# A change to a kernel

A Trainium2 kernel in raw Bass. Each change is traced through the code before it is run; then its result is given, and at the end why.

## The inputs

From the reference program:

~~~python
kernel_name = 'mk_xattn_ffn_d1_seqx_r4_735e3a'
~~~

The reference program's inputs, by name, type and shape:

~~~text
x: float32 [64, 128, 256]
ctx_1024: float32 [64, 128, 256]
mask_Bx1x1xS2_if1: int32 [64, 1, 1, 128]
L0_xattn_Wv: float32 [256, 256]
L0_xattn_bv: float32 [256]
L0_xattn_Wk: float32 [256, 256]
L0_xattn_bk: float32 [256]
L0_xattn_Wq: float32 [256, 256]
L0_xattn_bq: float32 [256]
L0_xattn_Wo: float32 [256, 256]
L0_xattn_bo: float32 [256]
L0_ffn_W1: float32 [256, 1024]
L0_ffn_b1: float32 [1024]
L0_ffn_W2: float32 [1024, 256]
L0_ffn_b2: float32 [256]
~~~

## The kernel

This version passes the check below.

~~~python
import numpy as np
import concourse.bass as bass
from concourse import mybir
from contextlib import ExitStack
B, S, E, HEADS, F = 64, 128, 256, 16, 1024
D = E // HEADS
P = 128
GB = 2
T = GB * S
GROUPS = B // GB
KT = E // P
FT = F // P
HH = P // D
QUADS = HEADS // 4
EPS = 1e-5
MASKED = float(np.float32(-1e20))
SCORE_SCALE = 1.0 / float(np.sqrt(D))
PAIRS = ((0, 0), (0, 1), (1, 0), (0, 2), (1, 1), (2, 0))
ROWS_PRODUCTS = len(PAIRS) * D
ROWS_MASK = ROWS_PRODUCTS + 3
ROWS_MAX = ROWS_MASK + 3
PAIR_OF_ONES = float(np.array([0x3F803F80], np.uint32).view(np.float32)[0])
def stage_lags():
    return {"N": 0, "A": 1, "B": 2, "C": 3, "G": 4, "F": 5}
LAG = stage_lags()
class Step:
    def __init__(self, pair, k, in_loop):
        self.pair, self.k, self.in_loop = pair, k, in_loop
    def has(self, stage):
        return self.in_loop or 0 <= self.k - LAG[stage] < GROUPS
    def before(self):
        return Step(self.pair, self.k - 1, self.in_loop)
    def parity(self, stage):
        return (self.k - LAG[stage]) % 2
    def group(self, stage):
        return self.pair * 2 + (self.k - LAG[stage])
    def count(self, stage, per, done):
        return self.pair * (2 * per) + (per * (self.k - LAG[stage]) + done)
    def count_alternate(self, stage, per, done):
        return self.pair * per + (per * ((self.k - LAG[stage]) // 2) + done)
def split3(value):
    parts, rest = [], np.float32(value)
    for _ in range(3):
        bits = np.array(rest, np.float32).view(np.uint32).astype(np.uint64)
        bits = ((bits + 0x7FFF + ((bits >> 16) & 1)) & 0xFFFF0000).astype(np.uint32)
        part = bits.view(np.float32)
        parts.append(float(part))
        rest = np.float32(rest - part)
    return parts
def build(nc, x, ctx_t, mask, wq, wk, wv, wo, w1, w2, bq, bk, bv, bo, b1, b2, out):
    fp32, f32r, bf16, i32 = mybir.dt.float32, mybir.dt.float32r, mybir.dt.bfloat16, mybir.dt.int32
    ALU, ACT, AX = mybir.AluOpType, mybir.ActivationFunctionType, mybir.AxisListType
    x_g = x.rearrange("(g j) p e -> g p j e", j=GB)
    out_g = out.rearrange("(g j) p e -> g p j e", j=GB)
    mask_g = mask.rearrange("(g j) a b k -> g (a b) (j k)", j=GB)
    ctx = ExitStack()
    with ctx:
        def sb(name, shape, dt=fp32):
            return ctx.enter_context(nc.sbuf_tensor(name, shape, dt))
        def sem(name):
            return ctx.enter_context(nc.semaphore(name))
        w_cols = {"wq": KT * E, "wk": KT * E, "wv": KT * E, "wo": KT * E, "w1": KT * F, "w2": FT * E}
        w_at = {n: sum(list(w_cols.values())[:i]) for i, n in enumerate(w_cols)}
        w_raw = sb("w_raw", [P, sum(w_cols.values())])
        w_hi = {n: sb(f"{n}_hi", [P, c], f32r) for n, c in w_cols.items()}
        w_lo = {n: sb(f"{n}_lo", [P, c], f32r) for n, c in w_cols.items()}
        bq_col, bk_col, b1_col = sb("bq_col", [P, KT]), sb("bk_col", [P, KT]), sb("b1_col", [P, FT])
        bv_row, bo_row, b2_row = sb("bv_row", [P, 1, E]), sb("bo_row", [P, 1, E]), sb("b2_row", [P, 1, E])
        ident = sb("ident", [P, P])
        ident_bf = sb("ident_bf", [P, P], bf16)
        minus_half = sb("minus_half", [P, GB])
        x_in = [sb(f"x_in{i}", [P, GB, E]) for i in range(2)]
        n_stats, n_mv = sb("n_stats", [P, GB, 6]), sb("n_mv", [P, GB, 2])
        n_var, n_rstd = sb("n_var", [P, GB]), sb("n_rstd", [P, GB])
        xn = sb("xn", [P, GB, E])
        ctx_in = [sb(f"ctx_in{i}", [P, KT, T]) for i in range(2)]
        mask_in = [sb(f"mask_in{i}", [P, T], i32) for i in range(2)]
        keep = sb("keep", [P, T])
        mask_parts, masked_part = sb("mask_parts", [3, T], bf16), sb("masked_part", [3, 1])
        ctx_hi, ctx_lo = sb("ctx_hi", [P, KT, T], f32r), sb("ctx_lo", [P, KT, T], f32r)
        xnT_hi, xnT_lo = sb("xnT_hi", [P, KT, T], f32r), sb("xnT_lo", [P, KT, T], f32r)
        q_rest, k_rest = sb("q_rest", [P, KT, T]), sb("k_rest", [P, KT, T])
        q_parts, k_parts = sb("q_parts", [P, 3, KT, T], bf16), sb("k_parts", [P, 3, KT, T], bf16)
        q_rows = [sb(f"q_rows{i}", [P, HEADS, T], bf16) for i in range(2)]
        k_rows = [sb(f"k_rows{i}", [P, HEADS, T], bf16) for i in range(2)]
        v_ones = [sb(f"v_ones{i}", [P, GB, HEADS, D, 2]) for i in range(2)]
        minus_max, max_rest = sb("minus_max", [P, HEADS]), sb("max_rest", [P, HEADS])
        max_parts = sb("max_parts", [P, 3, HEADS], bf16)
        max_rows = sb("max_rows", [3 * HEADS, S], bf16)
        probs = sb("probs", [P, HEADS, S])
        attn_raw = sb("attn_raw", [P, QUADS, T])
        numer, denom = sb("numer", [P, KT, T]), sb("denom", [P, KT, T])
        attn_hi, attn_lo = sb("attn_hi", [P, KT, T], f32r), sb("attn_lo", [P, KT, T], f32r)
        x_res, x2 = sb("x_res", [P, GB, E]), sb("x2", [P, GB, E])
        x2_bias = [sb(f"x2_bias{i}", [P, GB, E]) for i in range(2)]
        c_stats, c_mv = sb("c_stats", [P, GB, 6]), sb("c_mv", [P, GB, 2])
        c_var, c_rstd = sb("c_var", [P, GB]), sb("c_rstd", [P, GB])
        x2n = sb("x2n", [P, GB, E])
        x2T_hi, x2T_lo = sb("x2T_hi", [P, KT, T], f32r), sb("x2T_lo", [P, KT, T], f32r)
        hid = [sb(f"hid{i}", [P, 2, T]) for i in range(3)]
        hid_hi, hid_lo = sb("hid_hi", [P, FT, T], f32r), sb("hid_lo", [P, FT, T], f32r)
        scores = [ctx.enter_context(nc.psum_tensor(f"scores{i}", [P, HEADS // 2, S], fp32)) for i in range(2)]
        attn_ps = ctx.enter_context(nc.psum_tensor("attn_ps", [P, QUADS, S], fp32))
        bank = {n: ctx.enter_context(nc.psum_tensor(f"bank_{n}", [P, 2, T], fp32)) for n in "ABC"}
        max_ps = attn_ps[:, :, :].rearrange("p a b -> p (a b)").bitcast(bf16)[0:3 * HEADS, 0:S]
        w_loaded = {n: sem(f"{n}_loaded") for n in w_cols}
        consts_loaded, w_split_hi, w_split = sem("consts_loaded"), sem("w_split_hi"), sem("w_split")
        ident_zeroed, consts_set, masked_set = sem("ident_zeroed"), sem("consts_set"), sem("masked_set")
        q_rows_set, k_rows_set, v_ones_set = sem("q_rows_set"), sem("k_rows_set"), sem("v_ones_set")
        x_loaded, ctx_loaded = [sem("x_loaded0"), sem("x_loaded1")], [sem("ctx_loaded0"), sem("ctx_loaded1")]
        mask_loaded = [sem("mask_loaded0"), sem("mask_loaded1")]
        res_loaded, out_stored = sem("res_loaded"), [sem("out_stored0"), sem("out_stored1")]
        n_bn, n_ag, n_var_done, n_pow = sem("n_bn"), sem("n_ag"), sem("n_var_done"), sem("n_pow")
        xn_done, xnT_mm, xnT_hi_done, xnT_lo_done = sem("xn_done"), sem("xnT_mm"), sem("xnT_hi_done"), sem("xnT_lo_done")
        keep_done, mask_parts_done = sem("keep_done"), sem("mask_parts_done")
        ctx_hi_done, ctx_lo_done = sem("ctx_hi_done"), sem("ctx_lo_done")
        q_mm, k_mm, v_mm = sem("q_mm"), sem("k_mm"), sem("v_mm")
        q_out, k_out, q_hi_done, k_hi_done = sem("q_out"), sem("k_out"), sem("q_hi_done"), sem("k_hi_done")
        q_split, k_split, v_done = sem("q_split"), sem("k_split"), sem("v_done")
        q_rows_in, k_rows_in = [sem("q_rows_in0"), sem("q_rows_in1")], [sem("k_rows_in0"), sem("k_rows_in1")]
        scores_mm, max_done, max_split, maxT_mm, max_rows_done = sem("scores_mm"), sem("max_done"), sem("max_split"), sem("maxT_mm"), sem("max_rows_done")
        max_rows_in, shifted_mm, probs_done, attn_mm, attn_out = sem("max_rows_in"), sem("shifted_mm"), sem("probs_done"), sem("attn_mm"), sem("attn_out")
        packed = sem("packed")
        recip_done, attn_norm, attn_split, o_mm = sem("recip_done"), sem("attn_norm"), sem("attn_split"), sem("o_mm")
        res_bias, x2_done, x2_bias_done = sem("res_bias"), sem("x2_done"), sem("x2_bias_done")
        c_bn, c_ag, c_var_done, c_pow = sem("c_bn"), sem("c_ag"), sem("c_var_done"), sem("c_pow")
        x2n_done, x2T_mm, x2T_hi_done, x2T_lo_done = sem("x2n_done"), sem("x2T_mm"), sem("x2T_hi_done"), sem("x2T_lo_done")
        hid_mm, hid_out, hid_hi_done, hid_lo_done = sem("hid_mm"), sem("hid_out"), sem("hid_hi_done"), sem("hid_lo_done")
        f_mm, y_done = sem("f_mm"), sem("y_done")
        act_passed, sp_passed, pool_passed, dve_passed, pe_passed = sem("act_passed"), sem("sp_passed"), sem("pool_passed"), sem("dve_passed"), sem("pe_passed")
        def alone(eng, passed, semaphore, value):
            if isinstance(value, int):
                if value > 0:
                    eng.wait_ge(semaphore, value)
            else:
                eng.wait_ge(semaphore, value)
                eng.sem_inc(passed, 1)
        FILLS = [("xnT", "A", "C", xnT_lo_done, 1), ("q", "A", "B", q_out, 1), ("x2T", "G", "A", x2T_lo_done, 1),
                 ("k", "A", "C", k_out, 1), ("h0", "G", "B", hid_out, 4), ("h1", "G", "C", hid_out, 4),
                 ("h2", "G", "A", hid_out, 4), ("h3", "G", "B", hid_out, 4), ("v", "A", "C", v_done, 1),
                 ("f", "G", "A", y_done, 1), ("o", "C", "B", x2_done, 1)]
        BANK_OF = {name: bank[b] for name, _, b, _, _ in FILLS}
        def bank_free(eng, st, name):
            names = [f[0] for f in FILLS]
            me = FILLS[names.index(name)]
            here = [(st, f) for f in FILLS[:names.index(name)] if f[2] == me[2] and st.has(f[1])]
            prev, back = st, []
            while not here and not back:
                prev = prev.before()
                if not prev.in_loop and prev.k < 0:
                    return
                back = [(prev, f) for f in FILLS if f[2] == me[2] and prev.has(f[1])]
            at, f = (here or back)[-1]
            done = 1 if f[4] == 1 else int(f[0][1:]) + 1
            eng.wait_ge(f[3], at.count(f[1], f[4], done))
        def over_steps(eng, run_step):
            first = LAG["F"] + (GROUPS - LAG["F"]) % 2
            for k in range(first):
                run_step(Step(0, k, False))
            with eng.Fori(0, (GROUPS - first) // 2) as pair:
                run_step(Step(pair, first, True))
                run_step(Step(pair, first + 1, True))
            for k in range(GROUPS, GROUPS + LAG["F"]):
                run_step(Step(0, k, False))
        block = ctx.enter_context(nc.Block())
        @block.sync
        def _(sp):
            def load_weights(*names):
                for n in names:
                    w = {"wq": wq, "wk": wk, "wv": wv, "wo": wo, "w1": w1, "w2": w2}[n]
                    sp.dma_start(w_raw[:, w_at[n]:w_at[n] + w_cols[n]], w).then_inc(w_loaded[n], 16)
            def load_group(st):
                group, par = st.group("N"), st.parity("N")
                if st.in_loop or st.k > 1:
                    alone(sp, sp_passed, xn_done, st.count("A", GB, 0))
                    alone(sp, sp_passed, ctx_lo_done, st.count("A", 1, 0))
                    alone(sp, sp_passed, keep_done, st.count("A", 1, 0))
                    alone(sp, sp_passed, mask_parts_done, st.count("A", 1, 0))
                sp.dma_start(x_in[par][:, :, :], x_g[group]).then_inc(x_loaded[par], 16)
                if st.k == 0:
                    load_weights("wq", "wk")
                sp.dma_start(ctx_in[par][:, :, :], ctx_t[group]).then_inc(ctx_loaded[par], 16)
                sp.dma_start(mask_in[par][:, :], mask_g[group].to_broadcast((P, T))).then_inc(mask_loaded[par], 16)
            load_group(Step(0, 0, False))
            for t, v in ((bq_col, bq), (bk_col, bk), (b1_col, b1)):
                sp.dma_start(t[:, :], v).then_inc(consts_loaded, 16)
            for t, v in ((bv_row, bv), (bo_row, bo), (b2_row, b2)):
                sp.dma_start(t[:, 0, :], v.to_broadcast((P, E))).then_inc(consts_loaded, 16)
            load_weights("wv", "wo")
            def run_step(st):
                if st.has("N") and (st.in_loop or st.k > 0):
                    load_group(st)
                if st.k == 1:
                    load_weights("w1", "w2")
                if st.has("C"):
                    alone(sp, sp_passed, x2_done, st.count("C", 1, 0))
                    sp.dma_start(x_res[:, :, :], x_g[st.group("C")]).then_inc(res_loaded, 16)
                    alone(sp, sp_passed, attn_out, st.count("C", GB, GB))
                    alone(sp, sp_passed, attn_split, st.count("C", 2, 0))
                    for half, dst in ((0, numer), (1, denom)):
                        sp.dma_start(dst[:, :, :], attn_raw[half::2, :, :]).then_inc(packed, 16)
                if st.has("F"):
                    alone(sp, sp_passed, y_done, st.count("F", 1, 1))
                    sp.dma_start(out_g[st.group("F")], x2_bias[st.parity("F")][:, :, :]).then_inc(out_stored[st.parity("F")], 16)
                if st.has("A"):
                    par = st.parity("A")
                    if st.in_loop or st.k > LAG["A"] + 1:
                        alone(sp, sp_passed, shifted_mm, st.count("B", 2 * GB, 0))
                    alone(sp, sp_passed, mask_parts_done, st.count("A", 1, 1))
                    if st.k == LAG["A"]:
                        sp.wait_ge(k_rows_set, 2)
                        sp.wait_ge(q_rows_set, 2)
                    sp.dma_start(k_rows[par][ROWS_PRODUCTS:ROWS_MASK, :, :],
                                 mask_parts[:, :].unsqueeze(1).to_broadcast((3, HEADS, T))).then_inc(k_rows_in[par], 16)
                    for which, rows, parts, rows_in, hi_done, split in (
                            (0, q_rows, q_parts, q_rows_in, q_hi_done, q_split), (1, k_rows, k_parts, k_rows_in, k_hi_done, k_split)):
                        for part in range(3):
                            if part == 0:
                                alone(sp, sp_passed, hi_done, st.count("A", 1, 1))
                            else:
                                alone(sp, sp_passed, split, st.count("A", 3, part + 1))
                            for n in [n for n, pair in enumerate(PAIRS) if pair[which] == part]:
                                sp.dma_start(rows[par][n * D:(n + 1) * D, :, :].rearrange("d h t -> d (h t)"),
                                             parts[:, part, :, :].rearrange("p a t -> p (a t)")).then_inc(rows_in[par], 16)
            over_steps(sp, run_step)
            for stored in out_stored:
                sp.wait_ge(stored, 16 * GROUPS // 2)
        @block.gpsimd
        def _(pool):
            for t in (ident, ident_bf):
                nc.gpsimd.memset(t[:, :], 0.0).then_inc(ident_zeroed, 1)
            pool.wait_ge(ident_zeroed, 2)
            for t in (ident, ident_bf):
                nc.gpsimd.affine_select(out=t[:, :], in_=t[:, :], compare_op=ALU.not_equal, fill=1.0, base=0,
                                        pattern=[[-1, P]], channel_multiplier=1).then_inc(consts_set, 1)
            nc.gpsimd.memset(minus_half[:, :], -0.5).then_inc(consts_set, 1)
            pool.wait_ge(consts_set, 3)
            def set_ones():
                for i in range(2):
                    nc.gpsimd.memset(v_ones[i][:, :, :, :, :], 1.0).then_inc(v_ones_set, 1)
                    pool.wait_ge(v_ones_set, i + 1)
                for i in range(2):
                    nc.gpsimd.memset(k_rows[i][ROWS_PRODUCTS:P, :, :].bitcast(fp32), PAIR_OF_ONES).then_inc(k_rows_set, 1)
                    pool.wait_ge(k_rows_set, i + 1)
            def split_in_three(st, hi_done, done, parts, rest):
                alone(pool, pool_passed, hi_done, st.count("A", 1, 1))
                nc.gpsimd.tensor_tensor(rest[:, :, :], rest[:, :, :], parts[:, 0, :, :], ALU.subtract).then_inc(done, 1)
                alone(pool, pool_passed, done, st.count("A", 3, 1))
                nc.gpsimd.tensor_scalar(parts[:, 1, :, :], rest[:, :, :], 1.0, 1.0, ALU.mult, ALU.mult).then_inc(done, 1)
                alone(pool, pool_passed, done, st.count("A", 3, 2))
                nc.gpsimd.tensor_tensor(parts[:, 2, :, :], rest[:, :, :], parts[:, 1, :, :], ALU.subtract).then_inc(done, 1)
            def run_step(st):
                if st.has("C"):
                    alone(pool, pool_passed, res_loaded, st.count("C", 16, 16))
                    if st.k == LAG["C"]:
                        pool.wait_ge(consts_loaded, 6 * 16)
                    nc.gpsimd.tensor_tensor(x_res[:, :, :], x_res[:, :, :], bo_row[:, :, :].to_broadcast((P, GB, E)),
                                            ALU.add).then_inc(res_bias, 1)
                if st.has("A"):
                    split_in_three(st, q_hi_done, q_split, q_parts, q_rest)
                    if st.k > LAG["A"]:
                        split_in_three(st, k_hi_done, k_split, k_parts, k_rest)
                if st.has("C"):
                    alone(pool, pool_passed, recip_done, st.count("C", 2, 2))
                    nc.gpsimd.tensor_tensor(numer[:, :, :], numer[:, :, :], denom[:, :, :], ALU.mult).then_inc(attn_norm, 1)
                    alone(pool, pool_passed, attn_norm, st.count("C", 1, 1))
                    alone(pool, pool_passed, o_mm, st.count("C", 1, 0))
                    nc.gpsimd.tensor_scalar(attn_hi[:, :, :], numer[:, :, :], 1.0, 1.0, ALU.mult,
                                            ALU.mult).then_inc(attn_split, 1)
                    alone(pool, pool_passed, attn_split, st.count("C", 2, 1))
                    nc.gpsimd.tensor_tensor(attn_lo[:, :, :], numer[:, :, :], attn_hi[:, :, :].bitcast(fp32),
                                            ALU.subtract).then_inc(attn_split, 1)
                if st.has("N"):
                    alone(pool, pool_passed, n_var_done, st.count("N", 1, 1))
                    nc.gpsimd.tensor_tensor(n_rstd[:, :], n_var[:, :], minus_half[:, :], ALU.pow).then_inc(n_pow, 1)
                    par = st.parity("N")
                    alone(pool, pool_passed, ctx_loaded[par], st.count_alternate("N", 16, 16))
                    alone(pool, pool_passed, v_mm, st.count("N", 1, 0))
                    nc.gpsimd.tensor_scalar(ctx_hi[:, :, :], ctx_in[par][:, :, :], 1.0, 1.0, ALU.mult,
                                            ALU.mult).then_inc(ctx_hi_done, 1)
                    alone(pool, pool_passed, ctx_hi_done, st.count("N", 1, 1))
                    nc.gpsimd.tensor_tensor(ctx_lo[:, :, :], ctx_in[par][:, :, :], ctx_hi[:, :, :].bitcast(fp32),
                                            ALU.subtract).then_inc(ctx_lo_done, 1)
                if st.k == 0:
                    set_ones()
                if st.has("C"):
                    alone(pool, pool_passed, c_var_done, st.count("C", 1, 1))
                    nc.gpsimd.tensor_tensor(c_rstd[:, :], c_var[:, :], minus_half[:, :], ALU.pow).then_inc(c_pow, 1)
                    if st.has("F"):
                        alone(pool, pool_passed, out_stored[st.parity("F")], st.count_alternate("F", 16, 16))
                    nc.gpsimd.tensor_tensor(x2_bias[st.parity("C")][:, :, :], x2[:, :, :],
                                            b2_row[:, :, :].to_broadcast((P, GB, E)), ALU.add).then_inc(x2_bias_done, 1)
            over_steps(pool, run_step)
        @block.scalar
        def _(act):
            def weights_hi(*names):
                for n in names:
                    act.wait_ge(w_loaded[n], 16)
                    nc.scalar.activation(w_hi[n][:, :], w_raw[:, w_at[n]:w_at[n] + w_cols[n]], ACT.Copy).then_inc(w_split_hi, 1)
            weights_hi("wq", "wk")
            def run_step(st):
                def transposed_hi(stage, name, mm, hi, done, used, used_count):
                    alone(act, act_passed, mm, st.count(stage, 1, 1))
                    alone(act, act_passed, used, used_count)
                    nc.scalar.activation(hi[:, :, :], BANK_OF[name][:, :, :], ACT.Copy).then_inc(done, 1)
                def max_rows_out(j):
                    alone(act, act_passed, maxT_mm, st.count("B", GB, j + 1))
                    alone(act, act_passed, max_rows_in, st.count("B", 16 * GB, 16 * j))
                    nc.scalar.activation(max_rows[:, :], max_ps, ACT.Copy).then_inc(max_rows_done, 1)
                def max_rows_move(j):
                    alone(act, act_passed, max_rows_done, st.count("B", GB, j + 1))
                    act.dma_start(q_rows[st.parity("B")][ROWS_MASK:ROWS_MAX, :, j * S:(j + 1) * S],
                                  max_rows[:, :]).then_inc(max_rows_in, 16)
                def exps(j, half):
                    alone(act, act_passed, shifted_mm, st.count("B", 2 * GB, 2 * j + half + 1))
                    alone(act, act_passed, attn_mm, st.count("B", GB, j))
                    nc.scalar.activation(probs[:, half * 8:half * 8 + 8, :], scores[half][:, :, :], ACT.Exp,
                                         scale=SCORE_SCALE).then_inc(probs_done, 1)
                def attn_evac(stage, j):
                    alone(act, act_passed, attn_mm, st.count(stage, GB, j + 1))
                    if j == 0:
                        alone(act, act_passed, packed, st.count("B", 32, 0))
                    nc.scalar.activation(attn_raw[:, :, j * S:(j + 1) * S], attn_ps[:, :, :], ACT.Copy).then_inc(attn_out, 1)
                def hidden(i):
                    alone(act, act_passed, hid_mm, st.count("G", 4, i + 1))
                    if i in (0, 3):
                        alone(act, act_passed, hid_lo_done, st.count("G", 4, 0 if i == 0 else 1))
                    for u in range(2):
                        f = 2 * i + u
                        ins = nc.scalar.activation(hid[i % 3][:, u, :], BANK_OF[f"h{i}"][:, u, :], ACT.Relu,
                                                   bias=b1_col[:, f:f + 1])
                    ins.then_inc(hid_out, 1)
                def hidden_hi(i):
                    alone(act, act_passed, hid_out, st.count("G", 4, i + 1))
                    alone(act, act_passed, f_mm, st.count("G", 1, 0))
                    nc.scalar.activation(hid_hi[:, 2 * i:2 * i + 2, :], hid[i % 3][:, :, :], ACT.Copy).then_inc(hid_hi_done, 1)
                def queries_out():
                    if st.k == LAG["A"]:
                        act.wait_ge(consts_loaded, 6 * 16)
                    alone(act, act_passed, q_mm, st.count("A", 1, 1))
                    alone(act, act_passed, q_split, st.count("A", 3, 0))
                    for t in range(KT):
                        ins = nc.scalar.activation(q_rest[:, t, :], BANK_OF["q"][:, t, :], ACT.Identity, bias=bq_col[:, t:t + 1])
                    ins.then_inc(q_out, 1)
                def queries_top():
                    alone(act, act_passed, q_out, st.count("A", 1, 1))
                    top_part(q_rest, q_parts, q_rows_in, 96, q_hi_done)
                def top_part(rest, parts, rows_in, per, done):
                    if st.in_loop or st.k > LAG["A"]:
                        last = st.before()
                        alone(act, act_passed, rows_in[last.parity("A")], last.count_alternate("A", per, per))
                    nc.scalar.activation(parts[:, 0, :, :], rest[:, :, :], ACT.Copy).then_inc(done, 1)
                if st.has("C"):
                    attn_evac("C", 1)
                if st.has("A"):
                    transposed_hi("A", "xnT", xnT_mm, xnT_hi, xnT_hi_done, q_mm, st.count("A", 1, 0))
                if st.has("B"):
                    max_rows_out(0)
                    max_rows_move(0)
                if st.k == LAG["A"]:
                    weights_hi("wv", "wo")
                if st.has("A"):
                    queries_out()
                if st.has("G"):
                    transposed_hi("G", "x2T", x2T_mm, x2T_hi, x2T_hi_done, hid_mm, st.count("G", 4, 0))
                if st.has("A"):
                    queries_top()
                if st.has("B"):
                    exps(0, 0)
                if st.has("A"):
                    alone(act, act_passed, k_out, st.count("A", 1, 1))
                    top_part(k_rest, k_parts, k_rows_in, 112, k_hi_done)
                if st.k == LAG["A"]:
                    weights_hi("w1", "w2")
                if st.has("B"):
                    exps(0, 1)
                if st.has("G"):
                    hidden(0)
                    hidden_hi(0)
                    hidden(1)
                    hidden_hi(1)
                if st.has("B"):
                    attn_evac("B", 0)
                if st.has("G"):
                    hidden(2)
                    hidden_hi(2)
                if st.has("B"):
                    max_rows_out(1)
                if st.has("G"):
                    hidden(3)
                if st.has("B"):
                    max_rows_move(1)
                if st.has("G"):
                    hidden_hi(3)
                if st.has("B"):
                    exps(1, 0)
                    exps(1, 1)
            over_steps(act, run_step)
        @block.vector
        def _(dve):
            for n, r in enumerate((2, 1, 0)):
                if n:
                    dve.wait_ge(masked_set, n)
                nc.vector.memset(masked_part[0:r + 1, :], split3(MASKED)[r]).then_inc(masked_set, 1)
            dve.wait_ge(masked_set, 3)
            for i in range(2):
                nc.vector.memset(q_rows[i][ROWS_PRODUCTS:P, :, :].bitcast(fp32), PAIR_OF_ONES).then_inc(q_rows_set, 1)
            def weights_lo(*names):
                for n in names:
                    raw = w_raw[:, w_at[n]:w_at[n] + w_cols[n]]
                    dve.wait_ge(w_split_hi, list(w_cols).index(n) + 1)
                    nc.vector.tensor_tensor(w_lo[n][:, :], raw, w_hi[n][:, :].bitcast(fp32), ALU.subtract).then_inc(w_split, 1)
            def run_step(st):
                def statistics(stage, src, stats, mv, var, bn, ag, var_done):
                    for j in range(GB):
                        nc.vector.bn_stats(stats[:, j, :], src[:, j, :]).then_inc(bn, 1)
                    for j in range(GB):
                        alone(dve, dve_passed, bn, st.count(stage, GB, GB))
                        nc.vector.bn_aggr(mv[:, j, :], stats[:, j, :]).then_inc(ag, 1)
                    dve.wait_ge(ag, st.count(stage, GB, GB))
                    nc.vector.tensor_scalar_add(var[:, :], mv[:, :, 1], EPS).then_inc(var_done, 1)
                def normalise(stage, src, mv, rstd, pow_done, dst, done):
                    alone(dve, dve_passed, pow_done, st.count(stage, 1, 1))
                    for j in range(GB):
                        nc.vector.tensor_scalar(dst[:, j, :], src[:, j, :], mv[:, j, 0:1], rstd[:, j:j + 1],
                                                ALU.subtract, ALU.mult).then_inc(done, 1)
                def maxima(j):
                    for half in range(2):
                        alone(dve, dve_passed, scores_mm, st.count("B", 2 * GB, 2 * j + half + 1))
                        nc.vector.tensor_reduce(minus_max[:, half * 8:half * 8 + 8], scores[half][:, :, :], axis=AX.X,
                                                op=ALU.max, negate=True).then_inc(max_done, 1)
                    alone(dve, dve_passed, max_done, st.count("B", 2 * GB, 2 * j + 2))
                    alone(dve, dve_passed, maxT_mm, st.count("B", GB, j))
                    nc.vector.tensor_copy(max_parts[:, 0, :], minus_max[:, :]).then_inc(max_split, 1)
                    dve.wait_ge(max_split, st.count("B", 4 * GB, 4 * j + 1))
                    nc.vector.tensor_tensor(max_rest[:, :], minus_max[:, :], max_parts[:, 0, :], ALU.subtract).then_inc(max_split, 1)
                    dve.wait_ge(max_split, st.count("B", 4 * GB, 4 * j + 2))
                    nc.vector.tensor_copy(max_parts[:, 1, :], max_rest[:, :]).then_inc(max_split, 1)
                    dve.wait_ge(max_split, st.count("B", 4 * GB, 4 * j + 3))
                    nc.vector.tensor_tensor(max_parts[:, 2, :], max_rest[:, :], max_parts[:, 1, :], ALU.subtract).then_inc(max_split, 1)
                def transposed_lo(stage, name, hi, lo, hi_done, done):
                    alone(dve, dve_passed, hi_done, st.count(stage, 1, 1))
                    nc.vector.tensor_tensor(lo[:, :, :], BANK_OF[name][:, :, :], hi[:, :, :].bitcast(fp32),
                                            ALU.subtract).then_inc(done, 1)
                def hidden_lo(i):
                    alone(dve, dve_passed, hid_hi_done, st.count("G", 4, i + 1))
                    nc.vector.tensor_tensor(hid_lo[:, 2 * i:2 * i + 2, :], hid[i % 3][:, :, :],
                                            hid_hi[:, 2 * i:2 * i + 2, :].bitcast(fp32), ALU.subtract).then_inc(hid_lo_done, 1)
                def mask_out():
                    par = st.parity("A")
                    alone(dve, dve_passed, mask_loaded[par], st.count_alternate("A", 16, 16))
                    nc.vector.tensor_scalar(keep[:, :], mask_in[par][:, :], 0.0, None, ALU.not_equal).then_inc(keep_done, 1)
                    if st.in_loop or st.k > LAG["A"]:
                        last = st.before()
                        alone(dve, dve_passed, k_rows_in[last.parity("A")], last.count_alternate("A", 112, 112))
                    nc.vector.tensor_scalar(mask_parts[:, :], mask_in[par][0:3, :], 0.0, masked_part[:, 0:1],
                                            ALU.is_equal, ALU.mult).then_inc(mask_parts_done, 1)
                def keys_out():
                    alone(dve, dve_passed, k_mm, st.count("A", 1, 1))
                    alone(dve, dve_passed, keep_done, st.count("A", 1, 1))
                    alone(dve, dve_passed, k_split, st.count("A", 3, 0))
                    if st.k == LAG["A"]:
                        dve.wait_ge(consts_loaded, 6 * 16)
                    for t in range(KT):
                        ins = nc.vector.scalar_tensor_tensor(out=k_rest[:, t, :], in0=BANK_OF["k"][:, t, :],
                                                             scalar=bk_col[:, t:t + 1], in1=keep[:, :],
                                                             op0=ALU.add, op1=ALU.mult)
                    ins.then_inc(k_out, 1)
                def first_keys_split():
                    dve.wait_ge(k_hi_done, 1)
                    nc.vector.tensor_tensor(k_rest[:, :, :], k_rest[:, :, :], k_parts[:, 0, :, :], ALU.subtract).then_inc(k_split, 1)
                    dve.wait_ge(k_split, 1)
                    nc.vector.tensor_copy(k_parts[:, 1, :, :], k_rest[:, :, :]).then_inc(k_split, 1)
                    dve.wait_ge(k_split, 2)
                    nc.vector.tensor_tensor(k_parts[:, 2, :, :], k_rest[:, :, :], k_parts[:, 1, :, :], ALU.subtract).then_inc(k_split, 1)
                def reciprocals(tile):
                    alone(dve, dve_passed, packed, st.count("C", 32, 32))
                    nc.vector.reciprocal(denom[:, tile, :], denom[:, tile, :]).then_inc(recip_done, 1)
                def values_out():
                    if st.k == LAG["A"]:
                        dve.wait_ge(v_ones_set, 2)
                    alone(dve, dve_passed, v_mm, st.count("A", 1, 1))
                    for j in range(GB):
                        ins = nc.vector.tensor_tensor(
                            v_ones[st.parity("A")][:, j, :, :, 0], BANK_OF["v"][:, j, :].rearrange("p (h d) -> p h d", d=D),
                            bv_row[:, 0, :].rearrange("p (h d) -> p h d", d=D), ALU.add)
                    ins.then_inc(v_done, 1)
                if st.has("B"):
                    maxima(0)
                if st.has("A"):
                    transposed_lo("A", "xnT", xnT_hi, xnT_lo, xnT_hi_done, xnT_lo_done)
                if st.has("G"):
                    alone(dve, dve_passed, x2T_mm, st.count("G", 1, 0))
                    normalise("G", x2, c_mv, c_rstd, c_pow, x2n, x2n_done)
                if st.has("F"):
                    alone(dve, dve_passed, f_mm, st.count("F", 1, 1))
                    alone(dve, dve_passed, x2_bias_done, st.count("F", 1, 1))
                    y = x2_bias[st.parity("F")]
                    nc.vector.tensor_tensor(y[:, :, :], BANK_OF["f"][:, :, :], y[:, :, :], ALU.add).then_inc(y_done, 1)
                if st.has("A"):
                    mask_out()
                if st.has("C"):
                    reciprocals(0)
                if st.has("G"):
                    transposed_lo("G", "x2T", x2T_hi, x2T_lo, x2T_hi_done, x2T_lo_done)
                if st.k == LAG["A"]:
                    weights_lo("wv", "wo")
                if st.has("A"):
                    keys_out()
                if st.k == LAG["A"]:
                    first_keys_split()
                if st.has("C"):
                    reciprocals(1)
                if st.has("N"):
                    par = st.parity("N")
                    alone(dve, dve_passed, x_loaded[par], st.count_alternate("N", 16, 16))
                    statistics("N", x_in[par], n_stats, n_mv, n_var, n_bn, n_ag, n_var_done)
                if st.has("B"):
                    maxima(1)
                if st.has("G"):
                    hidden_lo(0)
                    hidden_lo(1)
                    hidden_lo(2)
                if st.has("N"):
                    alone(dve, dve_passed, xnT_mm, st.count("N", 1, 0))
                    normalise("N", x_in[st.parity("N")], n_mv, n_rstd, n_pow, xn, xn_done)
                if st.has("G"):
                    hidden_lo(3)
                if st.has("A"):
                    values_out()
                if st.has("C"):
                    alone(dve, dve_passed, o_mm, st.count("C", 1, 1))
                    alone(dve, dve_passed, res_bias, st.count("C", 1, 1))
                    alone(dve, dve_passed, x2_bias_done, st.count("C", 1, 0))
                    nc.vector.tensor_tensor(x2[:, :, :], BANK_OF["o"][:, :, :], x_res[:, :, :], ALU.add).then_inc(x2_done, 1)
                    alone(dve, dve_passed, x2_done, st.count("C", 1, 1))
                    statistics("C", x2, c_stats, c_mv, c_var, c_bn, c_ag, c_var_done)
                if st.k == 0:
                    weights_lo("wq", "wk")
                if st.k == LAG["A"]:
                    weights_lo("w1", "w2")
            over_steps(dve, run_step)
        @block.tensor
        def _(pe):
            w = {n: (w_hi[n][:, :].rearrange("p (k m) -> p k m", k=KT if n != "w2" else FT),
                     w_lo[n][:, :].rearrange("p (k m) -> p k m", k=KT if n != "w2" else FT)) for n in w_cols}
            def three_passes(out_ap, lhs, rhs, steps, first=True, last=True):
                runs = [(a, b, k) for k in steps for a, b in ((1, 0), (0, 1), (0, 0))]
                for n, (a, b, k) in enumerate(runs):
                    ins = nc.tensor.matmul(out_ap, lhs(a, k), rhs(b, k), start=first and n == 0,
                                           stop=last and n == len(runs) - 1)
                return ins
            def run_step(st):
                def score_rows(j, rows, done, slot_free):
                    par = st.parity("B")
                    for half in range(2):
                        slot_free(half)
                        for i in range(8):
                            h = half * 8 + i
                            ks = k_rows[par][0:rows, h, j * S:(j + 1) * S]
                            qs = q_rows[par][0:rows, h, j * S:(j + 1) * S]
                            a, b = (qs, ks) if rows == ROWS_MASK else (ks, qs)
                            ins = nc.tensor.matmul(scores[half][:, i, :], a, b, start=True, stop=True)
                        ins.then_inc(done, 1)
                def plain_scores(j):
                    if j == 0:
                        par = st.parity("B")
                        pe.wait_ge(q_rows_in[par], st.count_alternate("B", 96, 96))
                        pe.wait_ge(k_rows_in[par], st.count_alternate("B", 112, 112))
                    def slot_free(half):
                        if st.in_loop or st.k > LAG["B"] or j > 0:
                            pe.wait_ge(probs_done, st.count("B", 2 * GB, 2 * j - 1 + half))
                    score_rows(j, ROWS_MASK, scores_mm, slot_free)
                def max_transpose(j):
                    alone(pe, pe_passed, max_split, st.count("B", 4 * GB, 4 * j + 4))
                    alone(pe, pe_passed, attn_out, st.count("B", GB, j))
                    nc.tensor.transpose(max_ps, max_parts[:, :, :].rearrange("p a h -> p (a h)"),
                                        ident_bf[:, :]).then_inc(maxT_mm, 1)
                def shifted_scores(j):
                    pe.wait_ge(max_rows_in, st.count("B", 16 * GB, 16 * (j + 1)))
                    def slot_free(half):
                        pe.wait_ge(max_done, st.count("B", 2 * GB, 2 * j + half + 1))
                    score_rows(j, ROWS_MAX, shifted_mm, slot_free)
                def attend(stage, j):
                    par = st.parity(stage)
                    pe.wait_ge(probs_done, st.count(stage, 2 * GB, 2 * j + 2))
                    pe.wait_ge(v_done, st.count(stage, 1, 1))
                    for quad in range(QUADS):
                        for r in range(4):
                            h = 4 * quad + r
                            ins = nc.tensor.matmul(attn_ps[32 * r:32 * r + 32, quad, :],
                                                   v_ones[par][:, j, h, :, :].rearrange("p d a -> p (d a)"),
                                                   probs[:, h, :], start=True, stop=True)
                    ins.then_inc(attn_mm, 1)
                def transposes(stage, name, src, src_done, mm):
                    bank_free(pe, st, name)
                    pe.wait_ge(src_done, st.count(stage, GB, GB))
                    for t in range(KT):
                        for j in range(GB):
                            ins = nc.tensor.transpose(BANK_OF[name][:, t, j * S:(j + 1) * S],
                                                      src[:, j, t * P:(t + 1) * P], ident[:, :])
                    ins.then_inc(mm, 1)
                def project(name, w_name, hi, lo, mm):
                    bank_free(pe, st, name)
                    for t in range(KT):
                        ins = three_passes(BANK_OF[name][:, t, :],
                                           lambda a, k: w[w_name][a][:, k, t * P:(t + 1) * P],
                                           lambda b, k: (hi, lo)[b][:, k, :], range(KT))
                    ins.then_inc(mm, 1)
                def rows_out(name, pair, w_name, mm):
                    bank_free(pe, st, name)
                    for j in range(GB):
                        ins = three_passes(BANK_OF[name][:, j, :],
                                           lambda a, k: pair[a][:, k, j * S:(j + 1) * S],
                                           lambda b, k: w[w_name][b][:, k, :], range(KT))
                    ins.then_inc(mm, 1)
                def second_product(stage, j, half):
                    steps = range(half * FT // 2, (half + 1) * FT // 2)
                    if j == 0:
                        if half == 0:
                            bank_free(pe, st, "f")
                        pe.wait_ge(hid_lo_done, st.count(stage, 4, 2 * half + 2))
                    ins = three_passes(BANK_OF["f"][:, j, :], lambda a, k: (hid_hi, hid_lo)[a][:, k, j * S:(j + 1) * S],
                                       lambda b, k: w["w2"][b][:, k, :], steps, half == 0, half == 1)
                    if j == GB - 1 and half == 1:
                        ins.then_inc(f_mm, 1)
                def first_product(i):
                    bank_free(pe, st, f"h{i}")
                    if i == 0:
                        pe.wait_ge(x2T_lo_done, st.count("G", 1, 1))
                    for u in range(2):
                        f = 2 * i + u
                        ins = three_passes(BANK_OF[f"h{i}"][:, u, :], lambda a, k: w["w1"][a][:, k, f * P:(f + 1) * P],
                                           lambda b, k: (x2T_hi, x2T_lo)[b][:, k, :], range(KT))
                    ins.then_inc(hid_mm, 1)
                a, b, c, g, f = st.has("A"), st.has("B"), st.has("C"), st.has("G"), st.has("F")
                if b:
                    plain_scores(0)
                if c:
                    attend("C", 1)
                if a:
                    if st.k == LAG["A"]:
                        pe.wait_ge(consts_set, 3)
                    transposes("A", "xnT", xn, xn_done, xnT_mm)
                if f:
                    second_product("F", 1, 0)
                    second_product("F", 1, 1)
                if b:
                    max_transpose(0)
                if a:
                    pe.wait_ge(xnT_lo_done, st.count("A", 1, 1))
                    if st.k == LAG["A"]:
                        pe.wait_ge(w_split, 1)
                    project("q", "wq", xnT_hi, xnT_lo, q_mm)
                if g:
                    transposes("G", "x2T", x2n, x2n_done, x2T_mm)
                if a:
                    pe.wait_ge(ctx_lo_done, st.count("A", 1, 1))
                    if st.k == LAG["A"]:
                        pe.wait_ge(w_split, 2)
                    project("k", "wk", ctx_hi, ctx_lo, k_mm)
                if b:
                    shifted_scores(0)
                if g:
                    if st.k == LAG["G"]:
                        pe.wait_ge(w_split, 6)
                    first_product(0)
                    first_product(1)
                if b:
                    plain_scores(1)
                    attend("B", 0)
                if g:
                    first_product(2)
                    first_product(3)
                if b:
                    max_transpose(1)
                if a:
                    if st.k == LAG["A"]:
                        pe.wait_ge(w_split, 3)
                    rows_out("v", (ctx_hi, ctx_lo), "wv", v_mm)
                if g:
                    second_product("G", 0, 0)
                if c:
                    if st.k == LAG["C"]:
                        pe.wait_ge(w_split, 4)
                    pe.wait_ge(attn_split, st.count("C", 2, 2))
                    rows_out("o", (attn_hi, attn_lo), "wo", o_mm)
                if b:
                    shifted_scores(1)
                if g:
                    second_product("G", 0, 1)
            over_steps(pe, run_step)
_INS = ["x", "ctx_t", "mask", "wq", "wk", "wv", "wo", "w1", "w2", "bq", "bk", "bv", "bo", "b1", "b2"]
def kernel(**inputs):
    import concourse.bacc as bacc
    from concourse.bass_utils import run_bass_kernel_spmd
    n = {k.replace("L0_xattn_", "").replace("L0_ffn_", ""): np.asarray(v) for k, v in inputs.items()}
    def tiles(w):
        return w.reshape(w.shape[0] // P, P, w.shape[1]).transpose(1, 0, 2).reshape(P, -1)
    def by_dim(w):
        return w.reshape(w.shape[0], HH, KT, D).transpose(0, 2, 3, 1).reshape(w.shape[0], E)
    wo = n["Wo"].reshape(2, KT, 4, D, E).transpose(1, 2, 3, 0, 4).reshape(E, E)
    arrays = {
        "x": n["x"],
        "ctx_t": n["ctx_1024"].reshape(GROUPS, GB, S, KT, P).transpose(0, 4, 3, 1, 2).reshape(GROUPS, P, KT, T),
        "mask": n["mask_Bx1x1xS2_if1"],
        "wq": tiles(by_dim(n["Wq"])), "wk": tiles(by_dim(n["Wk"])), "wv": tiles(n["Wv"]), "wo": tiles(wo),
        "w1": tiles(n["W1"]), "w2": tiles(n["W2"]),
        "bq": by_dim(n["bq"][None]).reshape(KT, P).T, "bk": by_dim(n["bk"][None]).reshape(KT, P).T,
        "bv": n["bv"][None], "bo": n["bo"][None], "b1": n["b1"].reshape(FT, P).T, "b2": n["b2"][None],
    }
    arrays = {k: np.ascontiguousarray(v) for k, v in arrays.items()}
    nc = bacc.Bacc("TRN2", target_bir_lowering=False, num_devices=1)
    args = [nc.dram_tensor(f"in_{k}", arrays[k].shape, mybir.dt.from_np(arrays[k].dtype), kind="ExternalInput").ap()
            for k in _INS]
    out = nc.dram_tensor("out", (B, S, E), mybir.dt.float32, kind="ExternalOutput").ap()
    build(nc, *args, out)
    r = run_bass_kernel_spmd(nc, [{f"in_{k}": arrays[k] for k in _INS}], core_ids=[0])
    return r.results[0]["out"]
~~~

## The check

Each version is built for the chip and then run in the instruction-level simulator with its race detector on. The run must end, and the outputs must be finite and agree with the reference within bounds. A version can fail by a data race, a semaphore race, a deadlock, NaN or inf, wrong values, a read of memory that it has not written, or a refusal by the build. The simulator fills memory that was never written with NaN and refuses most reads of bytes that still belong to an earlier tile.

## Change 1, to the kernel above

~~~diff
--- before.py
+++ after.py
@@ -207,9 +207,9 @@
                     if st.in_loop or st.k > LAG["A"] + 1:
                         alone(sp, sp_passed, shifted_mm, st.count("B", 2 * GB, 0))
                     alone(sp, sp_passed, mask_parts_done, st.count("A", 1, 1))
-                    if st.k == LAG["A"]:
-                        sp.wait_ge(k_rows_set, 2)
-                        sp.wait_ge(q_rows_set, 2)
+                    if st.k <= LAG["A"] + 1:
+                        sp.wait_ge(k_rows_set, st.k)
+                        sp.wait_ge(q_rows_set, st.k)
                     sp.dma_start(k_rows[par][ROWS_PRODUCTS:ROWS_MASK, :, :],
                                  mask_parts[:, :].unsqueeze(1).to_broadcast((3, HEADS, T))).then_inc(k_rows_in[par], 16)
                     for which, rows, parts, rows_in, hi_done, split in (
@@ -235,13 +235,12 @@
                                         pattern=[[-1, P]], channel_multiplier=1).then_inc(consts_set, 1)
             nc.gpsimd.memset(minus_half[:, :], -0.5).then_inc(consts_set, 1)
             pool.wait_ge(consts_set, 3)
-            def set_ones():
-                for i in range(2):
-                    nc.gpsimd.memset(v_ones[i][:, :, :, :, :], 1.0).then_inc(v_ones_set, 1)
-                    pool.wait_ge(v_ones_set, i + 1)
-                for i in range(2):
-                    nc.gpsimd.memset(k_rows[i][ROWS_PRODUCTS:P, :, :].bitcast(fp32), PAIR_OF_ONES).then_inc(k_rows_set, 1)
-                    pool.wait_ge(k_rows_set, i + 1)
+            def set_ones(i):
+                nc.gpsimd.memset(k_rows[i][ROWS_PRODUCTS:P, :, :].bitcast(fp32), PAIR_OF_ONES).then_inc(k_rows_set, 1)
+                pool.wait_ge(k_rows_set, i + 1)
+                nc.gpsimd.memset(v_ones[i][:, :, :, :, :], 1.0).then_inc(v_ones_set, 1)
+                pool.wait_ge(v_ones_set, i + 1)
+            set_ones(0)
             def split_in_three(st, hi_done, done, parts, rest):
                 alone(pool, pool_passed, hi_done, st.count("A", 1, 1))
                 nc.gpsimd.tensor_tensor(rest[:, :, :], rest[:, :, :], parts[:, 0, :, :], ALU.subtract).then_inc(done, 1)
@@ -282,7 +281,8 @@
                     nc.gpsimd.tensor_tensor(ctx_lo[:, :, :], ctx_in[par][:, :, :], ctx_hi[:, :, :].bitcast(fp32),
                                             ALU.subtract).then_inc(ctx_lo_done, 1)
                 if st.k == 0:
-                    set_ones()
+                    pool.wait_ge(ctx_lo_done, 1)
+                    set_ones(1)
                 if st.has("C"):
                     alone(pool, pool_passed, c_var_done, st.count("C", 1, 1))
                     nc.gpsimd.tensor_tensor(c_rstd[:, :], c_var[:, :], minus_half[:, :], ALU.pow).then_inc(c_pow, 1)
@@ -403,7 +403,7 @@
                     dve.wait_ge(masked_set, n)
                 nc.vector.memset(masked_part[0:r + 1, :], split3(MASKED)[r]).then_inc(masked_set, 1)
             dve.wait_ge(masked_set, 3)
-            for i in range(2):
+            def set_query_ones(i):
                 nc.vector.memset(q_rows[i][ROWS_PRODUCTS:P, :, :].bitcast(fp32), PAIR_OF_ONES).then_inc(q_rows_set, 1)
             def weights_lo(*names):
                 for n in names:
@@ -477,8 +477,8 @@
                     alone(dve, dve_passed, packed, st.count("C", 32, 32))
                     nc.vector.reciprocal(denom[:, tile, :], denom[:, tile, :]).then_inc(recip_done, 1)
                 def values_out():
-                    if st.k == LAG["A"]:
-                        dve.wait_ge(v_ones_set, 2)
+                    if st.k <= LAG["A"] + 1:
+                        dve.wait_ge(v_ones_set, st.k)
                     alone(dve, dve_passed, v_mm, st.count("A", 1, 1))
                     for j in range(GB):
                         ins = nc.vector.tensor_tensor(
@@ -504,7 +504,8 @@
                 if st.has("G"):
                     transposed_lo("G", "x2T", x2T_hi, x2T_lo, x2T_hi_done, x2T_lo_done)
                 if st.k == LAG["A"]:
-                    weights_lo("wv", "wo")
+                    weights_lo("wv")
+                    set_query_ones(0)
                 if st.has("A"):
                     keys_out()
                 if st.k == LAG["A"]:
@@ -538,7 +539,8 @@
                 if st.k == 0:
                     weights_lo("wq", "wk")
                 if st.k == LAG["A"]:
-                    weights_lo("w1", "w2")
+                    set_query_ones(1)
+                    weights_lo("wo", "w1", "w2")
             over_steps(dve, run_step)
         @block.tensor
         def _(pe):
~~~

### Trace

1. Hunks in order.
 - SP, stage A: the waits on `k_rows_set` and `q_rows_set`, once both `>= 2` at k=1, become `>= st.k` at k=1 and k=2.
 - Pool: `set_ones()` becomes `set_ones(i)`, with k_rows[i] first and v_ones[i] second. `set_ones(0)` runs before the steps.
 - Pool, k=0: `pool.wait_ge(ctx_lo_done, 1)`, then `set_ones(1)`.
 - DVE preamble: the loop of two q_rows memsets becomes the function `set_query_ones(i)`.
 - `values_out`: `v_ones_set >= 2` at k=1 becomes `>= st.k` at k=1 and k=2.
 - DVE, k=1 middle: `weights_lo("wv")` then `set_query_ones(0)`; "wo" leaves this place.
 - DVE, k=1 end: `set_query_ones(1)`, then `weights_lo("wo", "w1", "w2")`.

2. Step numbering. GROUPS = 32 and LAG["F"] = 5, so `first` = 5 + 27 % 2 = 6. Steps 0..5 are unrolled, the loop runs 13 pairs with `st.k` equal to 6 and 7, and 32..36 drain. `st.k` is always a Python int. Under `st.has("A")`, k starts at 1, so `st.k <= 2` selects exactly k=1 and k=2. In the loop 6 and 7 do not satisfy it, nor does the drain. A negative or zero threshold never arises.

3. Which buffer does each threshold cover? `parity("A")` is (k-1) % 2: k=1 gives 0 and k=2 gives 1. At k=1 SP writes k_rows[0] and q_rows[0], having waited for count 1; at k=2 it writes k_rows[1] and q_rows[1], having waited for count 2. At k=3 buffer 0 returns, already initialised. The index and the threshold agree.

4. k_rows. Pool emits memset k_rows[0], then `pool.wait_ge(k_rows_set, 1)`, and later memset k_rows[1]. Count 1 can therefore come only from k_rows[0]. SP's mask DMA to rows 96:99 overlaps the memset of 96:128, and `sp.wait_ge(k_rows_set, st.k)` stands directly before it for both buffers. Rows 99:102, the ones that `shifted_scores` reads, reach PE through the same wait: SP passes it, issues the DMAs, and PE waits `k_rows_in[par] >= 112`. These are closed for both parities.

5. q_rows. Can count 1 on `q_rows_set` be met by the second memset? Both are DVE instructions with no self-wait on that semaphore between them. The Trainium skill's PSUM page calls the VectorE queue strict FIFO, and many waited instructions lie between the two: `first_keys_split` waits on k_hi_done, which ACT raises after `k_out`, and `values_out` waits on v_mm. `k_out` is raised by DVE after memset 0 in its queue. The memset of q_rows[0] precedes all of it, so the value 1 means q_rows[0] and 2 means both. SP at k=1 may also see 2, which is harmless, since the semaphore only rises.

6. The other writer of q_rows rows 96:128 is ACT's `max_rows_move`, a DMA into rows 99:102. Could a late memset overwrite it, or race with it? For buffer 0 it runs at k=2. It follows maxT_mm, which follows max_split, which follows scores_mm, which follows `q_rows_in[0] >= 96`, whose DMAs SP issued after `q_rows_set >= 1`. For buffer 1 it runs at k=3 on the same chain with `q_rows_set >= 2`. The memset therefore comes first in both. SP's product DMAs cover rows 0:96 only, disjoint from the memset. PE's `plain_scores` reads rows 96:99 of q_rows as ones, and gets them through the same chain.

7. Does the delay of memset 0 make a cycle? SP at k=1 now blocks until DVE is past `weights_lo("wv")`. DVE before that in k=1: `transposed_lo` needs xnT_hi_done from ACT, which needs PE's transposes, which need xn_done from DVE k=0. `mask_out` needs mask_loaded[0], loaded before the steps; its `k_rows_in` wait is only for k > 1. `weights_lo("wv")` needs w_split_hi >= 3, which ACT raises in k=1 after `transposed_hi`, from the wv load that SP issued before the steps. Nothing here needs SP's A-stage DMAs of k=1. SP's own loads of w1, w2 and group 1 are issued before its block.

8. Does memset 1 at the end of DVE's k=1 make a cycle with SP at k=2? Before it, DVE needs k_mm, k_hi_done, n_var/n_pow for group 1, and v_mm. n_pow comes from Pool k=1 after `split_in_three` of q, which needs q_hi_done from ACT; the `k > 1` test keeps the first key split on DVE. The ACT `top_part` waits on `rows_in` only for k > 1. PE's k=1 needs w_split 1, 2 and 3, raised by wq, wk and wv. The statistics need x_loaded[1], which SP issued in `load_group(1)`. No item waits on SP's k=2. SP at k=2 also waits mask_parts_done >= 2, which DVE raises in k=2, later than memset 1 in its own queue, so the q_rows_set wait there adds no new dependency.

9. w_split order. DVE increments are still wq, wk, wv, wo, w1, w2, giving 1..6. PE waits 3 for wv at k=1, 4 for wo at k=3 and 6 for w1 and w2 at k=4. `weights_lo("wo")` waits w_split_hi >= 4, raised by ACT in k=1. "w1" and "w2" wait 5 and 6, from ACT's `weights_hi("w1", "w2")` after `top_part` of k; that needs k_out, which DVE raises in k=1 before the end. No cycle.

10. v_ones. `values_out` at k=1 writes element 0 of each pair in v_ones[0] after v_ones_set >= 1; at k=2 it writes v_ones[1] after >= 2. Pool waits for each count between memsets, so 1 means buffer 0. The index-1 ones reach PE through v_done. Was the initialising order of Pool reversed harmfully? k_rows and v_ones are separate tensors with separate semaphores.

11. Pool additions. `set_ones(0)` uses only tensors defined earlier and follows `consts_set >= 3`. The new `ctx_lo_done >= 1` wait is met by the instruction just before it, which Pool itself issued. Pool's set_ones(1) sits before the C branch, absent at k=0. Its waits are on its own memsets.

12. Legality. The memsets have the same access patterns, dtypes and partition start 96 as before. They have no inputs, so the two-input quadrant hang cannot take them as the first instruction. `set_query_ones` is defined in the DVE block before `run_step` uses it. No storage is added.

13. Weighing. No cycle, miscount or unordered pair was found. The riskiest new access is the late DVE memset of q_rows[1] at the end of k=1, against SP's and ACT's DMAs and PE's reads of that buffer. `sp.wait_ge(q_rows_set, st.k)` at k=2 closes it, since everything that uses rows 96:128 of that buffer follows SP's DMAs. The forecast is that the version passes.

Verdict before the run: it passes the check (chance of passing: 92 in 100).

### Result

The version passed the check.

## Why change 1 passed

A near version failed with a data race:

~~~text
RaceCondition: Serialization hazard (Pool instruction with Q7 core 6 writing SBUF partitions 96-111 then Pool instruction with Q7 core 0 writing SBUF partitions 96-111): the earlier instruction is Pool instruction #15 and engine Pool is only synchronized with Pool instructions through #14 when the current instruction issues; two Q7 cores both reading, or both writing, the same 16 SBUF partitions at the same time can corrupt data and hang the Pool engine (seen on trn2 hardware). Make the Pool engine wait for the earlier instruction's completion before it issues the current one.
Earlier instruction:
[cut]
~~~

From that version to this one:

~~~diff
--- before.py
+++ after.py
@@ -282,4 +282,5 @@
                                             ALU.subtract).then_inc(ctx_lo_done, 1)
                 if st.k == 0:
+                    pool.wait_ge(ctx_lo_done, 1)
                     set_ones(1)
                 if st.has("C"):
~~~

The result rests on the Pool order at k=0. The `ctx_lo` subtract covers all partitions from start 0, so core 6 writes partitions 96-111. The next compute instruction is the first in `set_ones(1)`, the memset of `k_rows[i][ROWS_PRODUCTS:P, :, :]`. It starts at 96, so core 0 writes 96-111. The tensors differ, yet two cores write the same 16 partitions.

The rule comes from the message: two Q7 cores both writing the same 16 partitions at once can corrupt data and hang Pool, so Pool must wait for the earlier completion. The Trainium skill's GPSIMD page supplies the ground: consecutive Pool instructions are not a barrier between cores.

`pool.wait_ge(ctx_lo_done, 1)` gives that wait. The near version lacked only this line. Its message names core 6, then core 0, on 96-111; the pair is likely the subtract and this memset.

In the kernel before the change, the `v_ones` memsets came first, also from start 0, and `pool.wait_ge(v_ones_set, i + 1)` stood before the `k_rows` memsets. Putting `k_rows` first removed that protection. Elsewhere `pool.wait_ge(consts_set, 3)` precedes `set_ones(0)`, and `pool.wait_ge(k_rows_set, i + 1)` separates start 96 from the following start 0. The simulator's pass settles nothing about a chip.

The trace in hindsight. The forecast was right. The semaphore thresholds and the deadlock checks in steps 2 to 9 hold on recount, and the run bears out the late memsets. The decisive Pool hazard was never examined. Step 11 noted that the new wait "is met by the instruction just before it" without saying what it prevents, and step 10 closed the reversed order only on separate tensors and semaphores.

Step 12 is false: "The memsets have the same access patterns, dtypes and partition start 96 as before". The `v_ones` memsets start at partition 0; only the `k_rows` and `q_rows` memsets start at 96. That difference in start is what shifts the cores. Step 13 accordingly named the `q_rows[1]` memset as riskiest and missed the Pool pair.

To carry over. When Pool instructions are reordered, compare the start partitions of each new pair: if they differ and both instructions write, or both read, some of the same partitions, look for a completion wait or an explicit drain between them, even when the tensors are different.
